# A change to a kernel

A Trainium2 kernel in raw Bass. Each change is traced through the code before it is run; then its result is given, and at the end why.

## The inputs

From the reference program:

~~~python
kernel_name = 'mk_adaln_d1_jaxref_r8_f7d8bc'
~~~

The reference program's inputs, by name, type and shape:

~~~text
L0_attn_x: float32 [16, 512, 128]
L0_attn_Win: float32 [128, 256]
L0_attn_bin_: float32 [256]
L0_attn_Bp: float32 [256, 16]
L0_attn_Cp: float32 [16, 256]
L0_attn_Dp: float32 [256]
L0_attn_Wout: float32 [256, 128]
L0_attn_bout: float32 [128]
L0_ffn_Wr: float32 [128, 8]
L0_ffn_br: float32 [8]
L0_ffn_W1: float32 [8, 128, 512]
L0_ffn_b1: float32 [8, 512]
L0_ffn_g1: float32 [8, 512]
L0_ffn_be1: float32 [8, 512]
L0_ffn_W2: float32 [8, 512, 128]
L0_ffn_b2: float32 [8, 128]
L0_ffn_g2: float32 [8, 128]
L0_ffn_be2: float32 [8, 128]
L0_c: float32 [16, 128]
L0_wmod: float32 [128, 768]
~~~

## The kernel

This version passes the check below. Parts that the changes do not touch are left out, as marked.

~~~python
from contextlib import ExitStack
import concourse.bass as bass
from concourse import mybir
def adaln_ssm_moe_kernel(nc, x_in, win_in, bin_in, bp_in, cp_in, dp_in, wout_in, bout_in, wr_in, br_in,
                         w1_in, b1_in, g1_in, be1_in, w2_in, b2_in, g2_in, be2_in, c_in, wmod_in, out):
    F32, F32R, BF16 = mybir.dt.float32, mybir.dt.float32r, mybir.dt.bfloat16
    I32, U32 = mybir.dt.int32, mybir.dt.uint32
    ALU = mybir.AluOpType
    ACT = mybir.ActivationFunctionType
    AX = mybir.AxisListType.X
    B, L, D = x_in.shape
    P = 128
    J = L // P
    T = B * L
    NT = T // P
    DI, NS = bp_in.shape
    CI = DI // P
    E, _, F = w1_in.shape
    CF = F // P
    TOPK = 2
    EPS = 1e-5
    DECAY = 0.9
    REGION = T + P
    EXPERT_TILES = TOPK * NT + E - 1
    SPARE = E * REGION
    NSPARE = EXPERT_TILES - TOPK * NT
    TAGS = 2
    ROW = TAGS + D
    TOKEN, EXPERT, H = slice(0, 1), slice(1, 2), slice(TAGS, TAGS + D)
    LOGITS = slice(TAGS + D, TAGS + D + E)
    NOWHERE = 65536.0
    ROUND1_BATCHES = 4
    GROUP_ENDS = (ROUND1_BATCHES, 7, 10, 13, 14, 15, 16)
# ... lines 34 to 39 left out
    rows_d = nc.dram_tensor("expert_rows", (SPARE + NSPARE * P, ROW), F32, kind="Internal").ap()
    results_d = nc.dram_tensor("expert_results", (TOPK * T, D), F32, kind="Internal").ap()
    results_v = results_d.rearrange("(n p k) d -> p n (k d)", p=P, k=TOPK)
    sums_d = nc.dram_tensor("column_sums", (2, E, D), F32, kind="Internal").ap()
    shifts_d = nc.dram_tensor("expert_shifts", (E, 3 * D), F32, kind="Internal").ap()
    gates_d = nc.dram_tensor("gate_b_rows", (1, B * D), F32, kind="Internal").ap()
    with ExitStack() as ctx:
        def sb(name, shape, dt=F32):
            return ctx.enter_context(nc.sbuf_tensor(name, shape, dt))
        def sem(name):
            return ctx.enter_context(nc.semaphore(name))
        bank = [ctx.enter_context(nc.psum_tensor(f"bank{n}", [P, 512], F32)) for n in range(8)]
        X = sb("X", [P, NT, D])
# ... lines 53 to 55 left out
        SLOTS = 8
# ... lines 57 to 73 left out
        RESULTS = 8
# ... lines 75 to 96 left out
        WIDE = P + E
        ident_wr = sb("ident_wr", [P, WIDE])
        ident, wr = ident_wr[:, 0:P], ident_wr[:, P:WIDE]
        before = sb("before", [P, P], BF16)
# ... lines 101 to 107 left out
        token_i = sb("token_i", [P, NT], I32)
        token = sb("token", [P, NT])
        padding = sb("padding", [P, ROW])
        lead = sb("lead", [P, NT])
# ... lines 112 to 131 left out
        RING = 6
        rows_ring = sb("rows_ring", [P, RING, J, TAGS + WIDE])
        rows = [rows_ring[:, k, :, :] for k in range(RING)]
        last_rows = rows_ring[:, RING - 1, :, :].rearrange("p j r -> p (j r)")
        cp = last_rows[0:NS, 0:DI]
        g1r, be1r = [last_rows[0:E * CF, DI + n * P:DI + (n + 1) * P] for n in range(2)]
        offs = rows_ring[:, RING - 2, 0, 0:P].bitcast(I32)
        logit = [sb(f"logit_{q}", [P, J, E]) for q in range(2)]
        best = sb("best", [P, NT, 8])
        besti = [sb(f"besti_{q}", [P, J, 8], U32) for q in range(2)]
        hot = [sb(f"hot_{q}", [P, J, TOPK, E]) for q in range(2)]
        hots = [sb(f"hots_{q}", [P, J + 1, E], BF16) for q in range(2)]
        region = sb("region", [P, E], BF16)
        placed = [sb(f"placed_{q}", [P, J, TOPK, E]) for q in range(2)]
        slot = [sb(f"slot_{k}", [P, J, TOPK], I32) for k in range(RING)]
        GROUPS = len(GROUP_ENDS)
        EE = GROUPS * E
# ... lines 149 to 171 left out
        DEPTH = 3
# ... lines 173 to 184 left out
        VS = 8
        vs = [wmod[:, (2 + n) * D:(3 + n) * D] for n in range(4)] + [win[:, n * D:(n + 1) * D] for n in range(2)] + [sb(f"vs_{n}", [P, D])[:] for n in range(6, VS)]
        second_gains = [t[0:E, :] for t in vs[VS - 2:]]
        TARGETS = 32
        target = [sb(f"target_{n}", [P, 1], I32) for n in range(TARGETS)]
        gate = sb("gate", [P, TOPK, NT])
        ACC = slice(WIDE, WIDE + J * E)
        COUNTS = slice(WIDE + J * E, WIDE + J * E + E)
        TABLE = WIDE + J * E + E
# ... lines 194 to 198 left out
        EARLY_TURN = 6
        EARLY = EXPERT_TILES // 8 + 1 - EARLY_TURN
        FIRST_COMBINED, LAST_PIECE = 53, EXPERT_TILES + 1
        GB_PARTS = 4
        LAST = B - 1
        HALF = J // 2
        LAST_SHIFTED = EXPERT_TILES - 5
        EARLY_H = 2
        def tiles_for(b):
            return GROUP_ENDS[[b < end for end in GROUP_ENDS].index(True)] * J * TOPK + E - 1
        def piece_tile(b, j):
            return FIRST_COMBINED + (b * J + j) * (LAST_PIECE - FIRST_COMBINED) // (EARLY * J - 1)
        def pieces_at(i):
            return [(b, j) for b in range(EARLY) for j in range(J) if piece_tile(b, j) == i]
        assert all(tiles_for(b) + 14 <= piece_tile(b, 0) for b in range(EARLY))
        WIDE_UNTIL = 32
# ... lines 215 to 220 left out
        def ring(i):
            return i % (2 * SLOTS) if i < WIDE_UNTIL else i % SLOTS
        def result_count(i):
            return 16 * (i // RESULTS + 1)
        def shift_lane(i):
            return ring(i) // 2 if i < WIDE_UNTIL else ring(i)
        def shift_uses(i):
            until = i // 2 * 2 + 2 if i < WIDE_UNTIL else i + 1
            return sum(shift_lane(m) == shift_lane(i) for m in range(until))
        def last_user(i):
            return max((m for m in range(i) if ring(m) == ring(i)), default=None)
# ... lines 232 to 241 left out
        TURNED = EARLY - 1
# ... lines 243 to 247 left out
        XL = B // 2
# ... lines 249 to 262 left out
        (n1_ready, t1_done, h1T_ready, xi0_done, xi1_done, xi0_ready, xi1_ready, z_done,
         scan_ready, mix_ready, mix_done) = [sem(n) for n in (
             "n1_ready", "t1_done", "h1T_ready", "xi0_done", "xi1_done", "xi0_ready", "xi1_ready", "z_done",
             "scan_ready", "mix_ready", "mix_done")]
        (x1_ready, n2_ready, t2_done, h2T_ready, back_done, rows_ready, logit_ready, best_ready,
         besti_ready, hot_ready, hots_ready, carry_ready, rank_done, placed_ready, slot_ready,
         ids_ready) = [sem(n) for n in (
             "x1_ready", "n2_ready", "t2_done", "h2T_ready", "back_done", "rows_ready", "logit_ready",
             "best_ready", "besti_ready", "hot_ready", "hots_ready", "carry_ready", "rank_done",
             "placed_ready", "slot_ready", "ids_ready")]
        mv_ready, ve_ready, guess_ready, nm_ready = [sem(n) for n in ("mv_ready", "ve_ready", "guess_ready", "nm_ready")]
        newton = [[sem(f"{what}{n}_ready") for what in ("sq", "hv", "rs")] for n in range(2)]
        cube_ready = sem("cube_ready")
        stats_ready, first_stats_ready, first_mv_ready = sem("stats_ready"), sem("first_stats_ready"), sem("first_mv_ready")
        ROW_LANES = 6
        rows_stored = [sem(f"row_group_stored{m}") for m in range(ROW_LANES)]
        sums_done, sums_copied, sums_stored, sums_loaded, w2_ready = (
            sem("sums_done"), sem("sums_copied"), sem("sums_stored"), sem("sums_loaded"), sem("w2_ready"))
# ... lines 281 to 301 left out
        def on(i, n):
            return not isinstance(i, int) or 0 <= i < n
        FIRST1, LAST1 = -2, B + 2
        SUMS_FROM, W2_FROM, W2_PIECES = 2, 12, 5
        SPLIT_FROM = 3
# ... lines 307 to 311 left out
        TURN = 8
        FIRST2, LAST2 = 0, EXPERT_TILES + 6
        assert E == B // 2
        def row_groups(batches, m):
            return 16 * len(range(m, batches * J * TOPK, ROW_LANES))
        def norms(s):
            return slice(0 if on(s - 3, EXPERT_TILES) else 1, 2 if on(s - 6, EXPERT_TILES) else 1)
        def run(step, first):
            for s in range(first, LAST1 + 1):
                step(s, s % 2, s // 2, s % RING)
        def run_tiles(step):
            for s in range(FIRST2, LAST2 + 1):
                step(s, s % TURN)
        def wide(ap):
            return ap.rearrange("p (o d) -> p o d", o=1)
        def tiles(b):
            return bass.ds(b * J, J)
        @block.sync
        def _(sp):
            sp.dma_start(c_sb[:], c_in).then_inc(c_loaded, 16)
            NX = NT // XL
# ... lines 333 to 347 left out
            def load_x(n):
                sp.dma_start(X[:, n * NX:(n + 1) * NX, :], x_v[:, n * NX:(n + 1) * NX, :]).then_inc(x_loaded[n], 16)
            def load_w1(n):
                sp.dma_start(w1_raw[:, n * W1E:(n + 1) * W1E, :], w1_in[n * W1E:(n + 1) * W1E].rearrange("e p f -> p e f")).then_inc(w1_loaded, 16)
# ... lines 352 to 386 left out
            AT_ONCE = 4
            row_of, expert_of = {}, {}
            def load_row_numbers(i):
                ids = range(i, min(i + AT_ONCE, EXPERT_TILES))
                _, values = nc.values_load_multi_w_load_instructions(
                    tile_row[0:1, i:ids[-1] + 1], engines=(mybir.EngineType.SP,), min_val=0, max_val=SPARE + (NSPARE - 1) * P,
                    skip_runtime_bounds_check_because="cut off at the first and the last row where the table is written")
                row_of.update(zip(ids, values))
            def load_expert_numbers(i):
                ids = range(i, min(i + AT_ONCE, EXPERT_TILES))
                _, values = nc.values_load_multi_w_load_instructions(
                    experts[0:1, i:ids[-1] + 1], engines=(mybir.EngineType.SP,), min_val=0, max_val=E - 1,
                    skip_runtime_bounds_check_because="a count of experts, cut off at E - 1")
                expert_of.update(zip(ids, values))
            for n in range(0, SLOTS, AT_ONCE):
                load_row_numbers(n)
            def rows_of_batches(count):
                for m in range(ROW_LANES):
                    sp.wait_ge(rows_stored[m], row_groups(count, m))
            rows_of_batches(ROUND1_BATCHES)
            def load_rows(i, n):
                sp.dma_start(hrow[n], rows_d[bass.ds(row_of[i], P), :]).then_inc(hrow_loaded[n], 16)
            SHIFT_LAG = SLOTS - 2
            def load_shifts(i):
                if i % AT_ONCE == 0:
                    load_expert_numbers(i)
                if i == SLOTS:
                    sp.wait_ge(b1_stored, 32)
                if last_user(i) is not None:
                    sp.wait_ge(y_ready, last_user(i) + 1)
                sp.dma_start(shift_rows[ring(i)], shifts_d[bass.ds(expert_of[i], 1), :].broadcast_to([P, 3 * D])).then_inc(shifts_loaded[shift_lane(i)], 16)
            def load_next(i):
                if i % AT_ONCE == 0:
                    load_row_numbers(i)
                sp.wait_ge(t3_done, i + 1 - SLOTS)
                sp.wait_ge(target_ready, i + 1 - SLOTS)
                load_rows(i, i % SLOTS)
                load_shifts(i - SHIFT_LAG)
# ... lines 425 to 429 left out
            def store_padding(e):
                if e == 0:
                    sp.wait_ge(counts_ready, 1)
                if e % AT_ONCE == 0:
                    _, values = nc.values_load_multi_w_load_instructions(
                        cnt_i[0:1, GROUPS - 1, e:e + AT_ONCE], engines=(mybir.EngineType.SP,), min_val=0, max_val=T)
                    count_of.update(zip(range(e, e + AT_ONCE), values))
                sp.dma_start(rows_d[bass.ds(count_of[e] + e * REGION, P), :], padding[:]).then_inc(padding_stored, 16)
            PADDED_AT = ROUND1 - E
# ... lines 439 to 442 left out
            FIRST_BATCHES = GROUP_ENDS[2]
            LAST_ROWS = FIRST_BATCHES * J * TOPK - E + 1
            sp.wait_ge(table_ready, 2)
            rows_of_batches(FIRST_BATCHES)
            def results_of(tiles_stored):
                for i in range(tiles_stored - RESULTS, tiles_stored):
                    sp.wait_ge(results_stored[i % RESULTS], result_count(i))
            def load_early(b):
                if b == 0 or tiles_for(b) > tiles_for(b - 1):
                    results_of(tiles_for(b))
                if b >= 2:
                    sp.wait_ge(early_sum_ready, (b - 1) * J)
                sp.dma_start(early01[b % 2], results_v[:, tiles(b), :]).then_inc(early_loaded[b % 2], 16)
            def store_early(b):
                sp.wait_ge(early_out_ready, (b + 1) * J)
                sp.dma_start(out_v[:, tiles(b), :], X[:, tiles(b), :]).then_inc(out_stored, 16)
            def load_gb(n):
                part = slice(n * B // GB_PARTS, (n + 1) * B // GB_PARTS)
                if n == 0:
                    sp.wait_ge(gb_stored, 16)
                    sp.wait_ge(w2_ready, W2_STEPS)
                sp.dma_start(gb_rows[:, part, :], gates_d.rearrange("o (b d) -> o b d", b=B)[:, part, :].broadcast_to(
                    [P, B // GB_PARTS, D])).then_inc(gb_loaded, 16)
            GB_AT = {ROUND1 + 6 + 2 * n: n for n in range(GB_PARTS)}
            STORED_AT = {piece_tile(b, 0) + 23: b for b in range(EARLY - 2)}
            LOADED_AT = {piece_tile(b, 0) + 1: b for b in range(EARLY)}
# ... lines 469 to 474 left out
                if i in GB_AT:
                    load_gb(GB_AT[i])
                if i in LOADED_AT:
                    load_early(LOADED_AT[i])
                if i in STORED_AT:
                    store_early(STORED_AT[i])
            for b in range(EARLY - 2):
                if piece_tile(b, 0) + 23 >= EXPERT_TILES:
                    store_early(b)
            def load_late(b):
                results_of(tiles_for(b))
                sp.dma_start(late01[b], results_v[:, tiles(b), :]).then_inc(late_loaded[b], 16)
            sp.wait_ge(early_sum_ready, (EARLY - 1) * J)
            load_late(11)
            for n in range(EXPERT_TILES - SHIFT_LAG, EXPERT_TILES):
                load_shifts(n)
            load_late(12)
            load_late(13)
            load_late(14)
            store_early(EARLY - 2)
            results_of(EXPERT_TILES)
            sp.wait_ge(y_done, EXPERT_TILES)
            sp.dma_start(late01[LAST][:, 0:HALF, :], results_v[:, LAST * J:LAST * J + HALF, :]).then_inc(late_loaded[LAST], 16)
            sp.dma_start(late01[LAST][:, HALF:J, :], results_v[:, LAST * J + HALF:B * J, :]).then_inc(last_half_loaded, 16)
            def store_late(b):
                sp.wait_ge(late_out_ready, b - TURNED + 1)
                sp.dma_start(out_v[:, tiles(b), :], X[:, tiles(b), :]).then_inc(out_stored, 16)
            def store_last(h):
                sp.wait_ge(last_out_ready, h + 1)
                half = slice(LAST * J + h * HALF, LAST * J + (h + 1) * HALF)
                sp.dma_start(out_v[:, half, :], X[:, half, :]).then_inc(out_stored, 16)
            for b in range(TURNED, LAST - 2):
                store_late(b)
            store_last(0)
            for b in range(LAST - 2, LAST):
                store_late(b)
            store_last(1)
            sp.wait_ge(out_stored, 16 * (B + 1))
        @block.gpsimd
        def _(pool):
            nc.gpsimd.iota(offs[:], pattern=[[1, P]], base=0, channel_multiplier=-1).then_inc(pool_consts, 1)
            nc.gpsimd.iota(iota_ei[:], pattern=[[1, E]], base=0, channel_multiplier=0).then_inc(pool_consts, 1)
            nc.gpsimd.iota(token_i[:], pattern=[[TOPK * P, NT]], base=0, channel_multiplier=TOPK).then_inc(pool_consts, 1)
            nc.gpsimd.memset(decay[:], DECAY).then_inc(pool_consts, 1)
            nc.gpsimd.memset(ones[:], 1.0).then_inc(pool_consts, 1)
            pool.wait_ge(dve_setup, SETUP_PADDING)
            nc.gpsimd.memset(b2_rows, 0.0).then_inc(b2_zeroed, 1)
            def rows_of(b):
                pool.wait_ge(rows_ready, b + 1)
                pool.wait_ge(ids_ready, b + 1)
                pool.wait_ge(slot_ready, b + 1)
                pool.nop(nofuse=True)
            def store_rows(q, n, g):
                if g >= ROW_LANES:
                    pool.wait_ge(rows_stored[g % ROW_LANES], 16 * (g // ROW_LANES))
                    pool.nop(nofuse=True)
                nc.gpsimd.indirect_dma_start(
                    out=rows_d, out_offset=bass.IndirectOffsetOnAxis(ap=slot[q][:, n // TOPK, n % TOPK:n % TOPK + 1], axis=0),
                    in_=rows[q][:, n // TOPK, 0:ROW], in_offset=None).then_inc(rows_stored[g % ROW_LANES], 16)
            sent = [0]
            def store_next(count):
                for n in range(sent[0], sent[0] + count):
                    store_rows(n // (J * TOPK) % RING, n % (J * TOPK), n)
                sent[0] += count
            def add_shift(i):
                k = ring(i)
                pool.wait_ge(vs_ready, i + 1)
                if last_user(i) is not None:
                    pool.wait_ge(results_stored[last_user(i) % RESULTS], result_count(last_user(i)))
                nc.gpsimd.tensor_tensor(wide(y[k]), wide(vs[i % VS]), wide(shift_rows[k][:, 2 * D:3 * D]), ALU.add).then_inc(y_ready, 1)
            def store_results(i):
                k = ring(i)
                pool.wait_ge(target_ready, i + 1)
                if i >= RESULTS:
                    pool.wait_ge(results_stored[i % RESULTS], result_count(i - RESULTS))
                if i >= LAST_SHIFTED:
                    pool.wait_ge(last_y_ready, i + 1 - LAST_SHIFTED)
                else:
                    pool.wait_ge(y_ready, i + 1)
                pool.nop(nofuse=True)
                nc.gpsimd.indirect_dma_start(
                    out=results_d, out_offset=bass.IndirectOffsetOnAxis(ap=target[i % TARGETS][:], axis=0),
                    in_=y[k], in_offset=None, bounds_check=TOPK * T - 1, oob_is_err=False,
                ).then_inc(results_stored[i % RESULTS], 16)
            FILLING = 7
            for b in range(B):
                rows_of(b)
                store_next(1)
                if b + 1 == B:
                    store_next(1)
                    break
                pool.wait_ge(scan_ready, min(b + 4, B))
                pool.nop(nofuse=True)
                store_next(1)
                pool.wait_ge(logit_ready, b + 2)
                pool.nop(nofuse=True)
                store_next(1)
                pool.wait_ge(besti_ready, b + 2)
                pool.nop(nofuse=True)
                store_next(1)
                pool.wait_ge(ids_ready, b + 2)
                pool.nop(nofuse=True)
                store_next(1)
                pool.wait_ge(mv_ready, min(b + 4, B))
                pool.nop(nofuse=True)
                store_next(1)
            for i in range(FILLING):
                pool.wait_ge(r_ready, i + 2)
                pool.nop(nofuse=True)
                store_next(1)
                pool.wait_ge(stf_ready, i + 1)
                pool.nop(nofuse=True)
                store_next(1)
            def early_gb_of(b, j):
                pool.wait_ge(early_sum_ready, b * J + j + 1)
                if b == 0 and j == 0:
                    pool.wait_ge(gb_loaded, 16 * GB_PARTS)
                if b >= 2:
                    pool.wait_ge(early_out_ready, (b - 2) * J + j + 1)
                nc.gpsimd.tensor_tensor(early_gb[b % 2][:, j:j + 1, :], ysum[b % 2][:, j:j + 1, :], gb_rows[:, b:b + 1, :],
                                        ALU.mult).then_inc(early_gb_ready, 1)
            def early_out_of(b, j):
                x_part = X[:, b * J + j:b * J + j + 1, :]
                pool.wait_ge(early_gb_ready, b * J + j + 1)
                nc.gpsimd.tensor_tensor(x_part, x_part, early_gb[b % 2][:, j:j + 1, :], ALU.add).then_inc(early_out_ready, 1)
            for i in range(LAST_SHIFTED):
                for b, j in pieces_at(i + 2):
                    if b < EARLY - 1:
                        early_gb_of(b, j)
                for b, j in pieces_at(i + 1):
                    if b < EARLY - 1:
                        early_out_of(b, j)
                add_shift(i)
                if i > 0:
                    store_results(i - 1)
                if i % 2 == 1 and sent[0] < B * J * TOPK:
                    store_next(1)
            assert sent[0] == B * J * TOPK
            for i in range(LAST_SHIFTED - 1, EXPERT_TILES):
                store_results(i)
        @block.scalar
        def _(act):
            act.wait_ge(c_loaded, 16)
            nc.scalar.activation(c_act[:], c_sb[:], ACT.Silu).then_inc(act_setup, 1)
            act.wait_ge(dve_setup, SETUP_PADDING)
            for e in range(E):
                ins = nc.scalar.activation(b1_parts[:, e, :], padding[:, TAGS:TAGS + 1].broadcast_to([P, F]), ACT.Copy)
            ins.then_inc(act_setup, 1)
            def split_b1():
                act.wait_ge(gains_loaded, 80)
                act.wait_ge(dve_setup, SETUP_PADDING)
                nc.scalar.activation(b1hi, b1f[:], ACT.Copy).then_inc(act_setup, 1)
                nc.scalar.activation(onesr[:], onesf[:], ACT.Copy).then_inc(act_setup, 1)
            def normalise(b, dst, x_tiles, rs_, nm_, pieces):
                for j in pieces:
                    ins = nc.scalar.activation(dst[:, j:j + 1, :], X[:, bass.ds(b * J + j, 1), :], ACT.Identity,
                                               bias=nm_[:, x_tiles + j:x_tiles + j + 1],
                                               scale=rs_[:, x_tiles + j:x_tiles + j + 1])
                return ins
            def high_part(i, of):
                act.wait_ge(t3_done, i + 1)
                nc.scalar.activation(h3hi[i % DEPTH], of, ACT.Copy).then_inc(h3hi_ready, 1)
            def hidden(i):
                act.wait_ge(h_done, i + 1)
                nc.scalar.activation(r[i % DEPTH], bank[1 + i % 2][:], ACT.Relu).then_inc(r_ready, 1)
            def hidden_turned(i):
                act.wait_ge(tr_done, i + 1)
                nc.scalar.activation(rT[i % DEPTH], bank[3 * (1 - i % 2)][:], ACT.Copy).then_inc(rT_ready, 1)
            def mixer_step(s, q, e, k):
# ... lines 644 to 677 left out
                if on(s - 2, B):
                    act.wait_ge(back_done, s - 1)
                    k2 = (k - 2) % RING
                    if on(s - 2 - RING, B):
                        for m in range(ROW_LANES):
                            act.wait_ge(rows_stored[m], row_groups(s - 1 - RING, m))
                    nc.scalar.activation(rows[k2][:, 0:J - 1, TAGS:], back, ACT.Copy)
                    nc.scalar.activation(rows[k2][:, J - 1:J, TAGS:], back_last, ACT.Copy).then_inc(rows_ready, 1)
                if on(s, B):
                    act.wait_ge(scan_ready, s + 1)
# ... lines 688 to 696 left out
            def half_gates():
                act.wait_ge(lead_ready, 1)
                nc.scalar.activation(gate[:, 0, :], lead[:], ACT.Tanh, scale=0.5).then_inc(half_gate_ready, 1)
                nc.scalar.activation(root_of_eps[:], eps[:], ACT.Sqrt)
            def early_y0g(b, j):
                if b == 0 and j == 0:
                    act.wait_ge(gates_ready, 1)
                if j == 0:
                    act.wait_ge(early_loaded[b % 2], b // 2 * 16 + 16)
                    if b >= 2:
                        act.wait_ge(early_sum_ready, (b - 1) * J)
                nc.scalar.activation(y0g[b % 2][:, j, :], early01[b % 2][:, j, 0:D], ACT.Copy,
                                     scale=gate[:, 0, b * J + j:b * J + j + 1]).then_inc(early_y0g_ready, 1)
            def late_y0g(b, groups):
                if groups[0] == 0:
                    act.wait_ge(late_loaded[b], 16)
                for j in groups:
                    nc.scalar.activation(late01[b][:, j, 0:D], late01[b][:, j, 0:D], ACT.Copy,
                                         scale=gate[:, 0, b * J + j:b * J + j + 1]).then_inc(early_y0g_ready, 1)
# ... lines 716 to 749 left out
            def write_late(b):
                act.wait_ge(late_total_done, b - TURNED + 1)
                nc.scalar.activation(X[:, tiles(b), :], late_total[b], ACT.Copy).then_inc(late_out_ready, 1)
            def late_y1g(b):
                for j in range(J):
                    ins = nc.scalar.activation(late01[b][:, j, D:2 * D], late01[b][:, j, D:2 * D], ACT.Copy,
                                               scale=gate[:, 1, b * J + j:b * J + j + 1])
                ins.then_inc(late_y1g_ready, 1)
# ... lines 758 to 769 left out
        def _(dve):
            vec = nc.vector
            done = [0]
            def mark(ins):
                ins.then_inc(dve_setup, 1)
                done[0] += 1
# ... lines 776 to 779 left out
            vec.tensor_scalar(base_e[:], iota_ei[:], float(REGION), None, ALU.mult)
            vec.tensor_copy(token[:], token_i[:])
            vec.tensor_scalar(own_tile[:], offs[:, 0:1], -1.0, None, ALU.mult)
            vec.memset(begin_row[:, EE:EE + 1], float(SPARE))
# ... lines 784 to 815 left out
            def gains_setup():
                dve.wait_ge(pe_setup, 4)
                vec.tensor_copy(g1T[:], bank[7][:, 0:E * CF])
                vec.tensor_scalar(be1_g1m[:, :, 1], bank[7][:, 0:E * CF], 1.0 / F, None, ALU.mult)
                mark(vec.tensor_copy(be1_g1m[:, :, 0], bank[7][:, E * CF:2 * E * CF]))
                assert done[0] == SETUP_SUMS
                dve.wait_ge(act_setup, 3)
                mark(vec.tensor_tensor(b1lo[:], b1f[:], b1hi, ALU.subtract))
                assert done[0] == SETUP_END
            ticks = [0]
            def after_table_steps():
                dve.wait_ge(table_step, ticks[0])
            def table_step_done(ins):
                ins.then_inc(table_step, 1)
                ticks[0] += 1
            def ends_of(parts):
                table_step_done(vec.tensor_tensor_scan(ends[:, 0:parts], onesf[:, 0:parts], nt_f[:, 0:parts], 0.0, ALU.mult, ALU.add))
            def passed(parts):
                vec.tensor_scalar(past[:, 0:parts], ends[:, 0:parts], own_tile[:], None, ALU.is_le)
                table_step_done(vec.scalar_tensor_tensor(hop[:, 0:parts], ends[:, 0:parts], own_tile[:], jump[:, 0:parts], ALU.is_le, ALU.mult))
            def own_sums(parts):
                vec.tensor_reduce(own_e[:], past[:, 0:parts], axis=AX, op=ALU.add)
                table_step_done(vec.tensor_reduce(own_hop[:], hop[:, 0:parts], axis=AX, op=ALU.add))
            def own_first_row():
                table_step_done(vec.scalar_tensor_tensor(own_row[:], own_tile[:], float(P), own_hop[:], ALU.mult, ALU.add))
            def spread_out():
                vec.tensor_scalar(spread[:, 0, :], ident[:], own_e[:], None, ALU.mult)
                ins = vec.tensor_scalar(spread[:, 1, :], ident[:], own_row[:], None, ALU.mult)
                ins.then_inc(spread_ready, 1)
            def round1_table(s, m):
                n = (s - TABLE1_FROM) * 5 + m
                if not 0 <= n < 10:
                    return
                if n == 0:
                    dve.wait_ge(placed_ready, ROUND1_BATCHES + 1)
                else:
                    after_table_steps()
                if n == 0:
                    table_step_done(vec.tensor_scalar(nt_i[:, 0:E], cnt_i[:, 0, :], P.bit_length() - 1, None, ALU.logical_shift_right))
                if n == 1:
                    table_step_done(vec.tensor_copy(nt_f[:, 0:E], nt_i[:, 0:E]))
                if n == 2:
                    vec.tensor_copy(full[:, E:2 * E], nt_f[:, 0:E])
                    table_step_done(vec.tensor_scalar(jump[:, 0:E], nt_f[:, 0:E], -float(P), float(REGION), ALU.mult, ALU.add))
                if n == 3:
                    ends_of(E)
                if n == 4:
                    passed(E)
                if n == 5:
                    own_sums(E)
                if n == 6:
                    own_first_row()
                if n == 7:
                    spread_out()
                if n == 8:
                    table_step_done(vec.scalar_tensor_tensor(hop[:, 0:E], full[:, E:2 * E], float(ROUND1), ends[:, 0:E], ALU.add, ALU.subtract))
                if n == 9:
                    table_step_done(vec.scalar_tensor_tensor(full[:, 0:E], hop[:, 0:E], 0.0, full[:, E:2 * E], ALU.max, ALU.min))
            def round2_table(n):
                if n == 0:
# ... lines 876 to 911 left out
            def write_table(of, begin, end):
                tile_of, row_of = of[:, TABLE:TABLE + end - begin], of[:, TABLE + P:TABLE + P + end - begin]
                vec.tensor_copy(tile_e[:, begin:end], tile_of)
                vec.tensor_scalar(experts[:, begin:end], tile_of, float(E - 1), None, ALU.min)
                vec.tensor_scalar(tile_row[:, begin:end], row_of, 0.0, float(SPARE + (NSPARE - 1) * P), ALU.max, ALU.min).then_inc(table_ready, 1)
            def first_stats(b, j):
                if j == 0:
                    dve.wait_ge(x_loaded[b * XL // B] if b else first_x_loaded, 16)
                ins = vec.bn_stats(st[b % 2][:, J + j, :], X[:, b * J + j:b * J + j + 1, :])
                if j == J - 1:
                    ins.then_inc(first_stats_ready, 1)
            def first_mv(b):
                dve.wait_ge(first_stats_ready, b + 1)
                dve.nop(nofuse=True)
                for j in range(J, 2 * J):
                    ins = vec.bn_aggr(mv[b % 2][:, j, :], st[b % 2][:, j, :])
                ins.then_inc(first_mv_ready, 1)
            def first_norm(b):
                for j in range(J):
                    first_stats(b, j)
                first_mv(b)
            def table_link(ins):
                table_step_done(ins)
                after_table_steps()
# ... lines 936 to 948 left out
            def scale_w2(s, m):
                n = (s - W2_FROM) * W2_PIECES + m
                if 0 <= n < E * CF:
                    if n == 0:
                        dve.wait_ge(sums_loaded, 16)
                    ins = vec.scalar_tensor_tensor(W2[:, n:n + 1, :], W2[:, n:n + 1, :], g1T[:, n:n + 1],
                                                   means[:, n // CF:n // CF + 1, :], ALU.mult, ALU.subtract)
                    if m == W2_PIECES - 1 or n == E * CF - 1:
                        ins.then_inc(w2_ready, 1)
            def copy_sums(half):
                part = slice(half * E // 2, (half + 1) * E // 2)
                dve.wait_ge(sums_done, half + 1)
                dve.wait_ge(b2_loaded, 16)
                vec.tensor_tensor(w2_sums[:, part, :], bank[4][0:2, :].rearrange("k (e d) -> k e d", d=D),
                                  b2_rows[:, part, :], ALU.add).then_inc(sums_copied, 1)
            def low_part(i, of):
                dve.wait_ge(h3hi_ready, i + 1)
                vec.tensor_tensor(h3lo[i % DEPTH], of, h3hi[i % DEPTH], ALU.subtract).then_inc(h3lo_ready, 1)
            def hidden_stats(i):
                dve.wait_ge(r_ready, i + 1)
                dve.nop(nofuse=True)
                vec.bn_stats(stf[i % 2][:], r[i % DEPTH]).then_inc(stf_ready, 1)
            def mixer_step(s, q, e, k):
                if s == B + 1:
                    for i in range(EARLY_H):
                        low_part(i, first_rows[i])
                if s == B + 2:
                    hidden_stats(0)
                p = 1 - q
                both = slice(0 if on(s - 1, B) else J, 2 * J if on(s + 2, B) else J)
                a, b, c = s - 1, s + 2, s - 3
                following = on(s + 3, B) and s >= 1
                root = s + 1 if s >= 1 else 1
                k3 = (k - 3) % RING
                any_norm = on(a, B) or on(b, B)
                if on(a, B):
                    dve.wait_ge(z_done, s)
                    vec.tensor_tensor_scan(scan[p][:], decay[:], bank[3][:], 0.0, ALU.mult, ALU.add).then_inc(scan_ready, 1)
                if s == 1:
                    dve.wait_ge(first_mv_ready, 3)
                    root_of(2)
                    first_norm(3)
                    gains_setup()
                if on(s - SPLIT_FROM - 1, E):
                    part = slice(s - SPLIT_FROM - 1, s - SPLIT_FROM)
                    dve.wait_ge(w1hi_ready, s - SPLIT_FROM)
                    vec.tensor_tensor(W1lo[:, part, :], w1_raw[:, part, :], W1hi[:, part, :], ALU.subtract).then_inc(w1lo_ready, 1)
                if s == SUMS_FROM + E // 2:
                    copy_sums(0)
                if s == SUMS_FROM + E:
                    copy_sums(1)
                if on(c, B):
                    dve.wait_ge(rows_ready, c + 1)
                    vec.tensor_tensor(logit[p][:], rows[k3][:, :, LOGITS],
                                      br[:].rearrange("p (o e) -> p o e", o=1).broadcast_to([P, J, E]),
                                      ALU.add).then_inc(logit_ready, 1)
                scale_w2(s, 0)
                round1_table(s, 0)
                if on(c, B):
                    dve.wait_ge(logit_ready, c + 1)
                    dve.nop(nofuse=True)
                    for j in range(J):
                        ins = vec.max(best[:, c * J + j, :], logit[p][:, j, :])
                    ins.then_inc(best_ready, 1)
                scale_w2(s, 1)
                round1_table(s, 1)
                if on(c, B):
                    dve.wait_ge(best_ready, c + 1)
                    dve.nop(nofuse=True)
                    for j in range(J):
                        ins = vec.max_index(besti[p][:, j, :], best[:, c * J + j, :], logit[p][:, j, :])
                    ins.then_inc(besti_ready, 1)
                if following:
                    first_stats(s + 3, 0)
                if on(c, B):
                    dve.wait_ge(besti_ready, c + 1)
                    vec.tensor_tensor(
                        hot[p][:], iota_e[:].rearrange("p (a b e) -> p a b e", a=1, b=1).broadcast_to([P, J, TOPK, E]),
                        besti[p][:, :, 0:TOPK].rearrange("p j (k o) -> p j k o", o=1).broadcast_to([P, J, TOPK, E]),
                        ALU.is_equal).then_inc(hot_ready, 1)
                    vec.tensor_copy(rows[k3][:, :, 0], token[:, tiles(c)])
                    dve.wait_ge(hot_ready, c + 1)
                    vec.tensor_tensor(hots[p][:, 0:J, :], hot[p][:, :, 0, :], hot[p][:, :, 1, :], ALU.add).then_inc(hots_ready, 1)
                if on(a, B):
                    xa = X[:, tiles(a), :]
                    dve.wait_ge(mix_done, s)
                    vec.tensor_tensor(xa, xa, bank[5][:].rearrange("p (j d) -> p j d", j=J), ALU.add).then_inc(x1_ready, 1)
                if on(c, B):
                    vec.tensor_copy(rows[k3][:, :, 1], besti[p][:, :, 0]).then_inc(ids_ready, 1)
                if on(a, B):
                    dve.wait_ge(x1_ready, s)
                    dve.nop(nofuse=True)
                    for j in range(J):
                        ins = vec.bn_stats(st[q][:, j, :], X[:, bass.ds(a * J + j, 1), :])
                    ins.then_inc(stats_ready, 1)
                if following:
                    first_stats(s + 3, 1)
                if on(a, B):
                    dve.wait_ge(stats_ready, s)
                    dve.nop(nofuse=True)
                    for j in range(J):
                        ins = vec.bn_aggr(mv[q][:, j, :], st[q][:, j, :])
                    ins.then_inc(mv_ready, 1)
                scale_w2(s, 2)
                round1_table(s, 2)
                def square(n):
                    if any_norm:
                        dve.wait_ge(newton[0][2] if n else guess_ready, root)
                        vec.tensor_tensor(sq[q][:, both], rs[q][:, both], rs[q][:, both], ALU.mult).then_inc(newton[n][0], 1)
                def times_v(n):
                    if any_norm:
                        dve.wait_ge(newton[n][0], root)
                        vec.scalar_tensor_tensor(hv[q][:, both], sq[q][:, both], -0.5 * 0.375 ** 3 if n else 1.0, ve[q][:, both],
                                                 ALU.mult, ALU.mult).then_inc(newton[n][1], 1)
                def cube():
                    if any_norm:
                        dve.wait_ge(newton[0][1], root)
                        vec.scalar_tensor_tensor(sq[q][:, both], hv[q][:, both], 10.0 / 3.0, hv[q][:, both], ALU.subtract,
                                                 ALU.mult).then_inc(cube_ready, 1)
                def refine(n):
                    if any_norm:
                        if n:
                            dve.wait_ge(newton[1][1], root)
                        else:
                            dve.wait_ge(cube_ready, root)
                        vec.scalar_tensor_tensor(rs[q][:, both], hv[q][:, both] if n else sq[q][:, both], 1.5 * 0.375 if n else 5.0,
                                                 rs[q][:, both], ALU.add, ALU.mult).then_inc(newton[n][2], 1)
                if any_norm:
                    if on(a, B):
                        dve.wait_ge(mv_ready, s)
                    if on(b, B):
                        dve.wait_ge(first_mv_ready, b + 1)
                    vec.tensor_scalar(ve[q][:, both], mv[q][:, both, 1], EPS, None, ALU.add).then_inc(ve_ready, 1)
                if following:
                    first_stats(s + 3, 2)
                if any_norm:
                    dve.wait_ge(ve_ready, root)
                    if on(s, B):
                        dve.wait_ge(n1_ready, s + 1)
                    if on(s - 3, B):
                        dve.wait_ge(n2_ready, s - 2)
                    vec.tensor_scalar(rs[q][:, both].bitcast(I32), ve[q][:, both].bitcast(I32), -0.5, float(0x5F3759DF),
                                      ALU.mult, ALU.add).then_inc(guess_ready, 1)
                if following:
                    first_stats(s + 3, 3)
                square(0)
                scale_w2(s, 3)
                round1_table(s, 3)
# ... lines 1097 to 1115 left out
                if on(c, B):
                    dve.wait_ge(placed_ready, c + 1)
                    with nc.allow_low_precision(reason="one whole number below 2**24 and zeros"):
                        vec.tensor_reduce(slot[k3][:], placed[p][:], axis=AX, op=ALU.add).then_inc(slot_ready, 1)
                times_v(1)
                scale_w2(s, 4)
# ... lines 1122 to 1127 left out
            first_norm(0)
            mixer_step(FIRST1, 0, FIRST1 // 2, FIRST1 % RING)
            for j in range(J):
                first_stats(1, j)
# ... lines 1132 to 1156 left out
            def target_of(i, n):
                dve.wait_ge(hrow_loaded[n], (i + SLOTS - n) * (16 // SLOTS))
                if i >= TARGETS:
                    dve.wait_ge(results_stored[(i - TARGETS) % RESULTS], result_count(i - TARGETS))
                vec.tensor_scalar(target[i % TARGETS][:], hrow[n][:, EXPERT], tile_e[:, i:i + 1],
                                  hrow[n][:, TOKEN], ALU.not_equal, ALU.add).then_inc(target_ready, 1)
            def last_y(i, p):
                k = ring(i)
                dve.wait_ge(vg_ready, i + 1)
                dve.wait_ge(rse_ready, i + 4)
                dve.wait_ge(results_stored[last_user(i) % RESULTS], result_count(last_user(i)))
                vec.scalar_tensor_tensor(wide(y[k]), wide(vg[p][:]), rse[p][:, 1:2], wide(shift_rows[k][:, 2 * D:3 * D]),
                                         ALU.mult, ALU.add).then_inc(last_y_ready, 1)
            def values(s, q, p):
                k5 = ring(s - 5)
                dve.wait_ge(y_done, s - 4)
                dve.wait_ge(shifts_loaded[shift_lane(s - 5)], 16 * shift_uses(s - 5))
                dve.wait_ge(rse_ready, s - 4)
                vec.scalar_tensor_tensor(wide(v0[p]), wide(bank[4 + p][:, 0:D]), rse[q][:, 0:1],
                                         wide(shift_rows[k5][:, 0:D]), ALU.mult, ALU.add).then_inc(v0_ready, 1)
            def reciprocals(s, p):
                both = norms(s - 1)
                dve.wait_ge(sde_ready, s - 3)
                if on(s - 9, LAST_SHIFTED):
                    dve.wait_ge(vs_ready, s - 8)
                vec.reciprocal(rse[p][:, both], sde[p][:, both]).then_inc(rse_ready, 1)
            def scaled(s, p):
                vec.scalar_tensor_tensor(wide(vg[p][:]), wide(v[p][:]), mve[p][:, 1, 0:1], wide(shift_rows[ring(s - 7)][:, D:2 * D]),
                                         ALU.subtract, ALU.mult).then_inc(vg_ready, 1)
                if s - 7 >= LAST_SHIFTED:
                    last_y(s - 7, p)
            def value_stats(s, q):
                dve.wait_ge(v_ready, s - 5)
                dve.nop(nofuse=True)
                vec.bn_stats(sty[q][:], v[q][:]).then_inc(sty_ready, 1)
            def value_norm(s, q):
                dve.wait_ge(sty_ready, s - 5)
                dve.nop(nofuse=True)
                return vec.bn_aggr(mve[q][:, 1, :], sty[q][:])
            def hidden_norm(s, q, p):
                dve.wait_ge(stf_ready, s - 2)
                dve.nop(nofuse=True)
                return vec.bn_aggr(mve[q][:, 0, :], stf[p][:])
            def last_step(s, n):
# ... lines 1201 to 1248 left out
            def all_gates():
                dve.wait_ge(half_gate_ready, 1)
                vec.tensor_scalar(gate[:, 1, :], gate[:, 0, :], -0.5, 0.5, ALU.mult, ALU.add)
                vec.tensor_scalar(gate[:, 0, :], gate[:, 0, :], 0.5, 0.5, ALU.mult, ALU.add).then_inc(gates_ready, 1)
            def early_sum(b, j):
                dve.wait_ge(early_y0g_ready, b * J + j + 1)
                if b >= 2 and j == 0:
                    dve.wait_ge(early_gb_ready, (b - 1) * J)
                ins = vec.scalar_tensor_tensor(ysum[b % 2][:, j, :], early01[b % 2][:, j, D:2 * D],
                                               gate[:, 1, b * J + j:b * J + j + 1], y0g[b % 2][:, j, :], ALU.mult, ALU.add)
                ins.then_inc(early_sum_ready, 1)
            def late_sum(b, groups):
                for j in groups:
                    dve.wait_ge(early_y0g_ready, b * J + j + 1)
                    ins = vec.scalar_tensor_tensor(late_sums[b][:, j, :], late01[b][:, j, D:2 * D],
                                                   gate[:, 1, b * J + j:b * J + j + 1], late01[b][:, j, 0:D], ALU.mult, ALU.add)
                    if b < LAST:
                        ins.then_inc(early_sum_ready, 1)
                if b == LAST:
                    ins.then_inc(last_sum_ready, 1)
# ... lines 1269 to 1273 left out
            for b in range(TURNED, LAST):
                of = late_products[b]
                if b in sums_in_banks:
                    of = sums_in_banks[b]
                    dve.wait_ge(late_sum_done, b - min(sums_in_banks) + 1)
                else:
                    if b >= EARLY:
# ... lines 1281 to 1294 left out
        def _(pe):
# ... lines 1296 to 1299 left out
            def keep_busy(times, to=6):
                for _ in range(times):
                    mm(bank[to][:, 0:P], ident[:], ident[:], start=True, stop=True)
# ... lines 1303 to 1313 left out
            def gains():
                pe.wait_ge(gains_loaded, 80)
                tr(bank[7][:, 0:E * CF], g1r[:], ident[0:E * CF, 0:E * CF])
                tr(bank[7][:, E * CF:2 * E * CF], be1r[:], ident[0:E * CF, 0:E * CF]).then_inc(pe_setup, 1)
            def sums_of(e):
                if e == 0:
                    pe.wait_ge(dve_setup, SETUP_SUMS)
                    pe.wait_ge(w2_loaded, 16)
                if e == E // 2:
                    pe.wait_ge(sums_copied, 1)
                for ch in range(CF):
                    ins = mm(bank[4][0:2, e * D % 512:e * D % 512 + D], be1_g1m[:, e * CF + ch, :],
                             W2[:, e * CF + ch, :], start=(ch == 0), stop=(ch == CF - 1))
                if e % (E // 2) == E // 2 - 1:
                    ins.then_inc(sums_done, 1)
            def transpose_batch(to, of):
                for j in range(J):
                    ins = tr(bank[to][:, j * P:(j + 1) * P], of(j), ident[:])
                return ins
            expert_of = {}
            def load_expert(i):
                _, values = nc.values_load_multi_w_load_instructions(
                    experts[0:1, i:i + 1], engines=(mybir.EngineType.PE,), min_val=0, max_val=E - 1,
                    skip_runtime_bounds_check_because="a count of experts, cut off at E - 1")
                expert_of[i] = values[0]
            def turn_rows(i, to):
                row_slot = i % SLOTS
                pe.wait_ge(hrow_loaded[row_slot], (i + SLOTS - row_slot) * (16 // SLOTS))
                tr(to, hrow[row_slot][:, H], ident[:]).then_inc(t3_done, 1)
            def hidden(i):
                e, q = expert_of[i], i % 2
                h = bank[1 + q][:].rearrange("p (o f) -> p o f", o=1)
                pe.wait_ge(h3lo_ready, i + 1)
                if i >= 2:
                    pe.wait_ge(r_ready, i - 1)
                mm(h, onesr[:], b1_parts[:, bass.ds(e, 1), :], start=True, stop=False)
                mm(h, h3hi[i % DEPTH], W1hi[:, bass.ds(e, 1), :], start=False, stop=False)
                mm(h, h3hi[i % DEPTH], W1lo[:, bass.ds(e, 1), :], start=False, stop=False)
                mm(h, h3lo[i % DEPTH], W1hi[:, bass.ds(e, 1), :], start=False, stop=True).then_inc(h_done, 1)
            def turn_hidden(i):
                pe.wait_ge(r_ready, i + 1)
                for ch in range(CF):
                    ins = tr(bank[3 * (1 - i % 2)][:, ch * P:(ch + 1) * P], r[i % DEPTH][:, ch * P:(ch + 1) * P], ident[:])
                ins.then_inc(tr_done, 1)
# ... lines 1358 to 1429 left out
            pe.wait_ge(carry_ready, B)
            pe.wait_ge(x1_ready, B)
            mm(bank[5][:, 0:E], ones[:], hots[B % 2][:, J, :], start=True, stop=True).then_inc(count_done, 1)
            pe.wait_ge(placed_ready, B)
# ... lines 1434 to 1463 left out
            for b in range(TURNED, LAST):
                mm(late_total[b], ident[:], X[:, tiles(b), :], start=True, stop=False)
            pe.wait_ge(v0_ready, EXPERT_TILES)
            keep_busy(24, to=5)
            def sum_of_halves(b, half):
                if half == 0:
                    pe.wait_ge(early_y0g_ready, (b + 1) * J)
                else:
                    pe.wait_ge(late_y1g_ready, b - min(sums_in_banks) + 1)
                ins = mm(sums_in_banks[b], ident[:], late01[b][:, :, half * D:(half + 1) * D], start=(half == 0), stop=(half == 1))
                if half == 1:
                    ins.then_inc(late_sum_done, 1)
            def total_of(b):
                pe.wait_ge(late_gb_ready, b - TURNED + 1)
                mm(late_total[b], ident[:], late_products[b], start=False, stop=True).then_inc(late_total_done, 1)
# ... lines 1479 to 1486 left out
SETUP_PADDING, SETUP_CT, SETUP_MOD, SETUP_GB, SETUP_MIX, SETUP_SUMS, SETUP_END = 2, 3, 4, 8, 12, 13, 14
_INS = ['L0_attn_x', 'L0_attn_Win', 'L0_attn_bin_', 'L0_attn_Bp', 'L0_attn_Cp', 'L0_attn_Dp', 'L0_attn_Wout',
        'L0_attn_bout', 'L0_ffn_Wr', 'L0_ffn_br', 'L0_ffn_W1', 'L0_ffn_b1', 'L0_ffn_g1', 'L0_ffn_be1', 'L0_ffn_W2',
        'L0_ffn_b2', 'L0_ffn_g2', 'L0_ffn_be2', 'L0_c', 'L0_wmod']
def kernel(**inputs):
# ... lines 1492 to 1496 left out
    for name in _INS:
        a = _np.ascontiguousarray(inputs[name])
        arrays[f"in_{name}"] = a
        args.append(nc.dram_tensor(f"in_{name}", a.shape, mybir.dt.from_np(a.dtype), kind="ExternalInput").ap())
    shape = tuple(inputs['L0_attn_x'].shape)
    args.append(nc.dram_tensor("out_x", shape, mybir.dt.float32, kind="ExternalOutput").ap())
# ... lines 1503 to 1506 left out
~~~

## The check

Each version is built for the chip and then run in the instruction-level simulator with its race detector on. The run must end, and the outputs must be finite and agree with the reference within bounds. A version can fail by a data race, a semaphore race, a deadlock, NaN or inf, wrong values, a read of memory that it has not written, or a refusal by the build. The simulator fills memory that was never written with NaN and refuses most reads of bytes that still belong to an earlier tile.

## Change 1, to the kernel above

~~~diff
--- before.py
+++ after.py
@@ -531,6 +531,14 @@
                 nc.gpsimd.indirect_dma_start(
                     out=rows_d, out_offset=bass.IndirectOffsetOnAxis(ap=slot[q][:, n // TOPK, n % TOPK:n % TOPK + 1], axis=0),
                     in_=rows[q][:, n // TOPK, 0:ROW], in_offset=None).then_inc(rows_stored[g % ROW_LANES], 16)
+            def tags_of(b):
+                pool.wait_ge(besti_ready, b + 1)
+                if b >= RING:
+                    for m in range(ROW_LANES):
+                        pool.wait_ge(rows_stored[m], row_groups(b + 1 - RING, m))
+                pool.nop(nofuse=True)
+                nc.gpsimd.tensor_copy(rows[b % RING][:, :, 0], token[:, tiles(b)])
+                nc.gpsimd.tensor_copy(rows[b % RING][:, :, 1], besti[(b + 1) % 2][:, :, 0]).then_inc(ids_ready, 1)
             sent = [0]
             def store_next(count):
                 for n in range(sent[0], sent[0] + count):
@@ -557,6 +565,7 @@
                     in_=y[k], in_offset=None, bounds_check=TOPK * T - 1, oob_is_err=False,
                 ).then_inc(results_stored[i % RESULTS], 16)
             FILLING = 7
+            tags_of(0)
             for b in range(B):
                 rows_of(b)
                 store_next(1)
@@ -569,10 +578,9 @@
                 pool.wait_ge(logit_ready, b + 2)
                 pool.nop(nofuse=True)
                 store_next(1)
-                pool.wait_ge(besti_ready, b + 2)
-                pool.nop(nofuse=True)
+                tags_of(b + 1)
                 store_next(1)
-                pool.wait_ge(ids_ready, b + 2)
+                pool.wait_ge(x1_ready, min(b + 4, B))
                 pool.nop(nofuse=True)
                 store_next(1)
                 pool.wait_ge(mv_ready, min(b + 4, B))
@@ -1014,6 +1022,8 @@
                 round1_table(s, 1)
                 if on(c, B):
                     dve.wait_ge(best_ready, c + 1)
+                    if on(c - 2, B):
+                        dve.wait_ge(ids_ready, c - 1)
                     dve.nop(nofuse=True)
                     for j in range(J):
                         ins = vec.max_index(besti[p][:, j, :], best[:, c * J + j, :], logit[p][:, j, :])
@@ -1026,15 +1036,12 @@
                         hot[p][:], iota_e[:].rearrange("p (a b e) -> p a b e", a=1, b=1).broadcast_to([P, J, TOPK, E]),
                         besti[p][:, :, 0:TOPK].rearrange("p j (k o) -> p j k o", o=1).broadcast_to([P, J, TOPK, E]),
                         ALU.is_equal).then_inc(hot_ready, 1)
-                    vec.tensor_copy(rows[k3][:, :, 0], token[:, tiles(c)])
                     dve.wait_ge(hot_ready, c + 1)
                     vec.tensor_tensor(hots[p][:, 0:J, :], hot[p][:, :, 0, :], hot[p][:, :, 1, :], ALU.add).then_inc(hots_ready, 1)
                 if on(a, B):
                     xa = X[:, tiles(a), :]
                     dve.wait_ge(mix_done, s)
                     vec.tensor_tensor(xa, xa, bank[5][:].rearrange("p (j d) -> p j d", j=J), ALU.add).then_inc(x1_ready, 1)
-                if on(c, B):
-                    vec.tensor_copy(rows[k3][:, :, 1], besti[p][:, :, 0]).then_inc(ids_ready, 1)
                 if on(a, B):
                     dve.wait_ge(x1_ready, s)
                     dve.nop(nofuse=True)
~~~

### Trace

1. The hunks, in order.
 - Pool gains `tags_of(b)`. It waits `besti_ready`, and from `RING` on also the six `rows_stored`. It copies `token` into column 0 of `rows[b % RING]` and `besti[(b + 1) % 2][:, :, 0]` into column 1, then increments `ids_ready`.
 - `tags_of(0)` is called before Pool's batch loop.
 - In the loop, the `besti_ready` wait and its nop become `tags_of(b + 1)`. The `ids_ready, b + 2` wait becomes `x1_ready, min(b + 4, B)`.
 - DVE waits `ids_ready, c - 1` before `max_index` when `on(c - 2, B)`.
 - DVE loses both tag copies, and with the second one the `ids_ready` increment.

2. Operand legality. Pool's copies touch only `rows_ring`, `token` and `besti`, all SBUF, and `tensor_copy` exists on Pool. The dtypes are F32 to F32 and U32 to F32. DVE made the same conversion before. No PSUM operand appears, and nothing is allocated, so no space sum is needed.

3. Who wrote `token` before Pool reads it? DVE writes it in setup with `vec.tensor_copy(token[:], token_i[:])`. `tags_of(0)` waits `besti_ready >= 1`, raised by a much later DVE instruction on an engine whose queue is strict FIFO. That chain also contains explicit waits after setup, so `token` is written.

4. Can the tag columns collide with ACT's write of the row? ACT writes `rows[k2][:, ..., TAGS:]` with `TAGS = 2`, and Pool writes columns 0 and 1. The bytes are disjoint. For reuse, b = 6 uses slot 0 again, and `row_groups(b + 1 - RING, m)` is `row_groups(1, m)`: all the scatters of batch 0. For b = 15 it is `row_groups(10, m)`, which covers batch 9, the last user of slot 3. The old bytes are drained before the write.

5. Do the slot aliases survive? `offs` lies in slot 4, and `cp`, `g1r` and `be1r` in slot 5. Pool reaches slot 4 only after `besti_ready >= 5`, which is step s = 7 on DVE. `own_tile` is computed in setup and the gains at s = 1. The use of `cp` is in omitted code, so nothing is rested on it. ACT also overwrites those slots for the same batches.

6. Does the indirect store see the tags? `rows_of(b)` waits `ids_ready, b + 1`, which `tags_of(b)` raises on its last copy. Column 0 is written by the Pool instruction just before. Each Q7 core works on its own 16 partitions in order, and completion of the second copy joins all cores, so column 0 has landed too.

7. Can the new waits deadlock? DVE at batch c needs `ids_ready >= c - 1`, raised by `tags_of(c - 2)`.
 - c = 2 (s = 5) needs 1, from `tags_of(0)`, which needs `besti_ready >= 1` from s = 3.
 - c = 3 (s = 6) needs 2, from `tags_of(1)` in iteration b = 0. That iteration first needs `scan_ready >= 4` and `logit_ready >= 2`, both from s = 4.
 - c = 15 (s = 18) needs 14, from `tags_of(13)` in b = 12. It needs `scan_ready >= 16`, from s = 16, and the preceding iteration's `x1_ready` and `mv_ready >= 15`, from s = 15.
 All are earlier than the waiting step.

8. Do the `rows_stored` waits in `tags_of` ask for stores not yet issued? `first_stats` is called with 0 to 3 and `J - 1` ends the group, so J is 4 and a batch has 8 scatters. The loop sends 6 per trip, so before `tags_of(b + 1)` Pool has sent 6b + 3. It needs 8(b - 4). At b = 5 that is 33 against 8, and at b = 14 it is 87 against 80. All needed stores are already issued.

9. `x1_ready, min(b + 4, B)` is a pacing wait. It is met at DVE step s = b + 4, and `min` holds it at B for the last trips. Nothing there starves. `ids_ready` now has a single incrementer, Pool, 16 times: once before the loop and once in each of the trips b = 0 to 14. The loop breaks at b = 15 before another call.

10. Does `tags_of` read the `besti` that DVE wrote? DVE writes `besti[p]`, with `p = 1 - q`, `q = s % 2` from `step(s, s % 2, s // 2, s % RING)`, and `c = s - 3`.
 - s = 3: q = 1, p = 0, c = 0, so batch 0 goes to `besti[0]`.
 - s = 4: q = 0, p = 1, c = 1, so batch 1 goes to `besti[1]`.
 - s = 18: p = 1, c = 15.
 Hence the index is c % 2. PE's final read `hots[B % 2][:, J, :]` agrees: batch 15 is in `hots[1]`, and the carry is placed in the other buffer, `hots[0]`.
 Pool reads `besti[(b + 1) % 2]`: index 1 for batch 0, index 0 for batch 1. This is the opposite buffer on every trip.

11. Consequence at b = 0. Pool waits `besti_ready >= 1` and reads `besti[1]`, whose first writer is `max_index` at s = 4. Does anything order that write after or before the read? The new guard `if on(c - 2, B)` is false for c = 1, so DVE does not wait for `ids_ready`. Pool waits only for the first `besti_ready`, not the second. The printed waits on DVE between s = 3 and that `max_index` (`z_done`, `rows_ready`, `logit_ready`, `best_ready`, `mix_done` and others) do not pass through Pool's tag copy. Read and write are unordered.

12. The next trip. `tags_of(1)` waits `besti_ready >= 2` and reads `besti[0]`. DVE's `max_index` for c = 2 writes `besti[0]` after `ids_ready >= 1`, which only covers `tags_of(0)`. Again nothing orders the pair. In the middle, `tags_of(7)` reads `besti[0]` while c = 8 writes it after `ids_ready >= 7`, which covers `tags_of(6)` only. The guard distance of two batches fits a same-parity read, not this one.

13. What else follows from the wrong buffer? At b = 0 in real time the read probably precedes the s = 4 write, so it takes never-written bytes. They are U32, so a NaN fill would be read as a whole number and converted to a finite float. The expert tag would then be wrong, and `target_of` compares `hrow[n][:, EXPERT]` with `tile_e`, so result rows would be misdirected. These values matter only if the run gets that far.

14. Weighing. The waits, counts and slot reuse hold. The fault is the index `(b + 1) % 2`. It makes Pool's read of `besti` unordered with DVE's `max_index` of the next batch, starting with `besti[1]` at c = 1, on every schedule. The read of unwritten U32 bytes is the nearest rival, and wrong expert tags come later. The forecast is a data race between Pool's tag copy and DVE's `max_index`.

Verdict before the run: it fails with a data race (chance of passing: 3 in 100).

### Result

The version read memory that it had not written, or went out of bounds.

~~~text
RuntimeError: Attempt to read data for sbuf tensor besti_1 (id: 98) accessed memory that's uninitialized
~~~

## Trying a fix

Step 10 found it: `besti[(b + 1) % 2]` is the buffer opposite to the one `max_index` fills. The message names `besti_1`, which `tags_of(0)` reads after `besti_ready >= 1` while only `besti_0` has been written. The index has to be `b % 2`.

~~~diff
--- before.py
+++ after.py
@@ -539,5 +539,5 @@
                 pool.nop(nofuse=True)
                 nc.gpsimd.tensor_copy(rows[b % RING][:, :, 0], token[:, tiles(b)])
-                nc.gpsimd.tensor_copy(rows[b % RING][:, :, 1], besti[(b + 1) % 2][:, :, 0]).then_inc(ids_ready, 1)
+                nc.gpsimd.tensor_copy(rows[b % RING][:, :, 1], besti[b % 2][:, :, 0]).then_inc(ids_ready, 1)
             sent = [0]
             def store_next(count):
~~~

`tags_of(b)` now reads what the awaited `max_index` wrote. Batch c next overwrites that buffer after `ids_ready >= c - 1`, which counts `tags_of(c - 2)`, so both directions are ordered. No wait or count changes. The remaining risk is a second fault that the first one hid, such as an omitted line that relied on DVE doing the tag copies. The printed waits show none, so a pass is likely. Chance of passing: 90 in 100.

The patched version passed the check.

The run confirms that `besti[b % 2]` passes the whole check; the patched version was not run on a chip. The patch cures the fault: each tag copy now reads the buffer that its `besti_ready` wait announces. It adds no wait and gives up nothing of the move to Pool. The printed code shows no second place with the wrong parity. The forecast looked for omitted readers in the printed waits only; the pass bears it out.

## Why change 1 failed

The deciding rule is the check's own: a `tensor_copy` that reads memory that the version has not written fails, whatever the dtype. Before the change both tag copies ran on DVE. The second read `besti[p]` with the same `p` that `max_index` used in that step, after the wait on `besti_ready`.

A chip would be harmed too (not run), by the code: batch 0 would take leftover bytes as expert tags, or batch 1's ids if Pool came late enough. Later batches would take another batch's ids, old or new. `target_of` compares that tag with `tile_e` to choose result rows.

The trace in hindsight. Steps 10 to 12 reach the true line and its parity. The error is in the ranking by steps 13 and 14. Step 13 said the read "probably precedes the s = 4 write". It then argued that U32 fill converts to a finite float, and concluded "These values matter only if the run gets that far". That assumed an unwritten read shows only through its values. The check lists "a read of memory that it has not written" as a failure in itself.

The printed order made that outcome likely. After `ins.then_inc(besti_ready, 1)` at s = 3, DVE still had `hot`, `hots`, the batch 2 residual add, the statistics and the rsqrt steps before the next `max_index`. Pool had one short copy before its read, with no earlier write of `besti[1]` in the printed code.

The race of steps 11 and 12 is real on the printed waits but was not reported. The patched version does not have it, nor the wrong tags. The recounted waits and scatter totals of steps 7 to 9 hold.

To carry over. When a copy from a two-buffer ring moves to another engine, work out the producer's index for the first batch and compare it with the consumer's. If the first read hits a buffer whose first write comes a step later, and nothing makes the read wait for that write, the read may come first. Where the code between makes that likely, rank the unwritten read above the race, for integer buffers as well.
